# A change to a kernel

A Trainium2 kernel in raw Bass. Each change is traced through the code before it is run; then its result is given, and at the end why.

## The inputs

From the reference program:

~~~python
kernel_name = 'mk_adj_resnorm_d4_adj_r2_41ba8f'
~~~

The reference program's inputs, by name, type and shape:

~~~text
x: float32 [32, 256, 256]
adj: int32 [32, 256, 256]
L0_gnn_w: float32 [256, 256]
L0_gnn_a1: float32 [256, 1]
L0_gnn_a2: float32 [256, 1]
L1_gnn_attn_w: float32 [3, 512]
L1_gnn_attn_b: float32 [3]
L1_gnn_W1: float32 [3, 256, 1024]
L1_gnn_b1: float32 [3, 1024]
L1_gnn_W2: float32 [3, 1024, 256]
L1_gnn_b2: float32 [3, 256]
L1_gnn_g1: float32 [3, 256]
L1_gnn_beta1: float32 [3, 256]
L1_gnn_g2: float32 [3, 256]
L1_gnn_beta2: float32 [3, 256]
L2_gnn_attn_w_src: float32 [256]
L2_gnn_attn_w_dst: float32 [256]
L2_gnn_attn_b: float32 [1]
L3_gnn_W: float32 [256, 256]
L3_gnn_a: float32 [512, 1]
~~~

## The kernel

This version passes the check below. Parts that the changes do not touch are left out, as marked.

~~~python
import concourse.bass as bass
from concourse import mybir
from contextlib import ExitStack
F32 = mybir.dt.float32
F32R = mybir.dt.float32r
I32 = mybir.dt.int32
I8 = mybir.dt.int8
ALU = mybir.AluOpType
ACT = mybir.ActivationFunctionType
P = 128
GRAPHS, N, D = 32, 256, 256
PAIRS = GRAPHS // 2
T = 2 * N // P
KT = D // P
TOK = 2 * N
LAYERS, FF = 3, 1024
FT = FF // P
BLOCKS = 6
UNITS = BLOCKS * PAIRS
FFN = (1, 2, 3)
PROJ = (0, 5)
TOPK = 5
ROW_FIRST = PAIRS + 2
ROW_LAST = 4 * PAIRS - 1
AVG_FIRST = 4 * PAIRS + 2
ALPHA = (0.1, 0.2, 0.2, 0.2, 0.2, 0.2)
EPS = 1e-5
BIG = 2.0 ** 64
FFN0 = FFN[0] * PAIRS
LAST = UNITS - PAIRS
CONSTS = 13
V_ATT, V_B1, V_G1, V_BETA1, V_SRC, V_DST, V_ROWS = 0, 12, 36, 42, 48, 50, 52
def graph_stack(nc, x, adj, w0, a0_src, a0_dst, attn_w, attn_b, w1, b1, w2, b2, g1, beta1, g2, beta2,
# ... lines 34 to 37 left out
    x_outer = nc.dram_tensor("x_outer", (P, PAIRS * T, D), F32, kind="Internal").ap()
    ctx = ExitStack()
    with ctx:
        def sb(name, shape, dt=F32):
            return ctx.enter_context(nc.sbuf_tensor(name, shape, dt))
        def sem(name):
            return ctx.enter_context(nc.semaphore(name))
        state = sb("state", [P, PAIRS * T, D])
# ... lines 46 to 51 left out
        a_rows = sb("a_rows", [P, 2, D])
        wa = sb("wa", [P, 2, 2, KT])
        dst_rep = sb("dst_rep", [P, 2, KT, P])
        vec_rows = sb("vec_rows", [V_ROWS, P])
        vec = sb("vec", [P, V_ROWS])
        score_b = sb("score_b", [P, BLOCKS])
        norm_w = sb("norm_w", [P, LAYERS, 4, D])
        ident = sb("ident", [P, P])
        neg_half = sb("neg_half", [P, T])
        x_front = sb("x_front", [P, T, D])
        x_mix = sb("x_mix", [P, T, D])
        xT = sb("xT", [P, KT, TOK])
        adj_mask = sb("adj_mask", [P, T, N], I8)
        loop_mask = sb("loop_mask", [P, T, N], I8)
        masked = sb("masked", [P, T, N])
        attn = sb("attn", [P, T, N])
        attnT = sb("attnT", [P, 2, KT, N])
        y = sb("y", [P, T, D])
        values = sb("values", [P, T, D])
# ... lines 71 to 76 left out
        y2 = sb("y2", [P, T, D])
# ... lines 78 to 85 left out
        inv_sum = sb("inv_sum", [P, T])
        inv_late = sb("inv_late", [P, T])
        top_a = sb("top_a", [P, T, 8])
        top_b = sb("top_b", [P, T, 8])
        stats = [sb(f"stats{i}", [P, T, 6]) for i in range(3)]
        mean_var = [sb(f"mean_var{i}", [P, T, 2]) for i in range(3)]
        var_eps = [sb(f"var_eps{i}", [P, T]) for i in range(3)]
        rstd = [sb(f"rstd{i}", [P, T]) for i in range(3)]
        adj_in = act[:, :, :].bitcast(I32).rearrange("p a (t j) -> p (a t) j", j=N)
        hT = attn[:, :, :].rearrange("p (u a) n -> p u (a n)", u=KT)
        x_saved = values
        elu_e = y2
        elu_r = h_res
        normed_avg = h_res
        bank = [ctx.enter_context(nc.psum_tensor(f"bank{i}", [P, 512], F32)) for i in range(8)]
        TR = bank[0:2]
        ACC = bank[2:4]
        HID = bank[4:8]
        def banks(before, b):
            return (HID[2:4], HID[0], HID[1]) if before in FFN and b in FFN else (HID[0:2], HID[2], HID[3])
        consts_in = sem("consts_in")
# ... lines 107 to 110 left out
        ident_ready = sem("ident_ready")
# ... lines 112 to 126 left out
        y2_saved = sem("y2_saved")
# ... lines 128 to 132 left out
        scored = sem("scored")
        s_scored = sem("s_scored")
        projected = sem("projected")
        values_ready = sem("values_ready")
        s_summed = sem("s_summed")
        d_summed = sem("d_summed")
        s_ready = sem("s_ready")
        max_ready = sem("max_ready")
        z_ready = sem("z_ready")
        m_ready = sem("m_ready")
        bias_ready = sem("bias_ready")
        exps_done = sem("exps_done")
        weights_made = sem("weights_made")
        inv_ready = sem("inv_ready")
        top_step = sem("top_step")
        attn_ready = sem("attn_ready")
        attn_turned = sem("attn_turned")
        attnT_a = sem("attnT_a")
        attnT_d = sem("attnT_d")
        mixed = sem("mixed")
        inv_kept = sem("inv_kept")
# ... lines 154 to 161 left out
        normed = [sem(f"normed{i}") for i in range(3)]
# ... lines 163 to 165 left out
        h_ready = sem("h_ready")
# ... lines 167 to 175 left out
        outer_added = sem("outer_added")
        taken = sem("taken")
        block = ctx.enter_context(nc.Block())
        def rows(pair):
            return bass.ds(pair * T, T)
        def words(w):
            return w[:, :, :].rearrange("p k f -> p (k f)").bitcast(F32)
        def columns(b, which):
            if b in PROJ:
                return wa[:, PROJ.index(b), which, :]
            if b in FFN:
                c = V_ATT + ((b - 1) * 2 + which) * KT
                return vec[:, c:c + KT]
            c = V_DST if which else V_SRC
            return vec[:, c:c + KT]
        def proj_unit(g, b):
            return g if b == 0 else g - LAST + PAIRS
        def by_rows(g, b):
            return ROW_FIRST <= g <= ROW_LAST if isinstance(g, int) else b in FFN
        def s_unit(g, b):
            low = g < ROW_FIRST if isinstance(g, int) else b == 0
            return g if low else g - (ROW_LAST - ROW_FIRST + 1)
        def own_values(g, b):
            return b == 4 and (not isinstance(g, int) or g >= AVG_FIRST)
        def block_of(g, near):
            return near if not isinstance(g, int) else int(g // PAIRS) if 0 <= g < UNITS else None
        def y_store(g, b):
            return g - {0: 0, 4: 3 * PAIRS, 5: 3 * PAIRS}[b]
        def drive(eng, step):
            def of(g):
                return int(g // PAIRS) if 0 <= g < UNITS else None
            def straight(k):
                step(k, of(k - 1), of(k), of(k + 1), of(k + 2))
            for k in (-2, -1):
                straight(k)
            for b in range(BLOCKS):
                first = 3 if b == 0 else 1
                for p in range(first):
                    straight(b * PAIRS + p)
                with eng.Fori(first, PAIRS - 4) as p:
                    step(p + b * PAIRS, b, b, b, b)
                for p in range(PAIRS - 4, PAIRS):
                    straight(b * PAIRS + p)
        def k_is(k, n):
            return isinstance(k, int) and k == n
        def known(g, least=1):
            return not isinstance(g, int) or g >= least
        @block.sync
        def _(sp):
# ... lines 225 to 230 left out
            def load_constants():
                for base, src in ((V_ATT, attn_w.rearrange("l (r q) -> (l r) q", q=P)),
# ... lines 233 to 237 left out
                    sp.dma_start(vec_rows[base:base + src.shape[0], :], src).then_inc(consts_in, 16)
                sp.dma_start(score_b[:, 1:4], attn_b.unsqueeze(0).to_broadcast([P, LAYERS])).then_inc(consts_in, 16)
                sp.dma_start(score_b[:, 4:5], l2_b.unsqueeze(0).to_broadcast([P, 1])).then_inc(consts_in, 16)
                for i, src in enumerate((g1, beta1, g2, beta2)):
                    sp.dma_start(norm_w[:, :, i, :], src.unsqueeze(0).to_broadcast([P, LAYERS, D])).then_inc(consts_in, 16)
                sp.dma_start(y[:, 0:LAYERS, :], b2.unsqueeze(0).to_broadcast([P, LAYERS, D])).then_inc(consts_in, 16)
                sp.wait_ge(wa_ready, 1)
                load_rows(0)
            def load_rows(l):
                for i in range(2):
                    sp.dma_start(a_rows[:, i, :], attn_w[l:l + 1, i * D:(i + 1) * D].to_broadcast([P, D])).then_inc(rows_in, 16)
            def load_quarter(l, q, raw, n):
                if q < 2:
                    sp.dma_start(raw[:, :, :].rearrange("p t n -> p (t n)"), w1[l, q * P:(q + 1) * P, :])\
                        .then_inc(chunk_in[n], 16)
                else:
                    src = w2[l, (q - 2) * 4 * P:(q - 1) * 4 * P, :].rearrange("(t p) n -> p t n", p=P)
                    sp.dma_start(raw[:, :, :], src).then_inc(chunk_in[n], 16)
            def load_mask(g, b):
                if known(g):
                    sp.wait_ge(max_ready, g)
                if b == 1 and isinstance(g, int):
                    sp.wait_ge(loops_made, min(g, PAIRS))
                sp.wait_ge(edges_saved, 16 * (g - b * PAIRS + 1))
                sp.sem_inc(taken, 1)
                sp.dma_start(adj_mask[:, :, :], edges[:, rows(g - b * PAIRS), :]).then_inc(mask_in, 16)
            def load_adj(g, b):
                a = proj_unit(g, b)
                if known(a):
                    sp.wait_ge(mask_made, a)
                if b == TOPK and isinstance(g, int):
                    sp.wait_ge(act_split, FT * 3 * PAIRS)
                sp.sem_inc(taken, 1)
                sp.dma_start(adj_in, adj_t[:, rows(g - b * PAIRS), :]).then_inc(adj_loaded, 16)
            def load_x(g, b, dst, done):
                if b - 1 in FFN:
                    sp.wait_ge(y2_saved, (g - PAIRS - FFN0 + 1) * 16)
                elif b > 0:
                    sp.wait_ge(y_saved, (y_store(g - PAIRS, b - 1) + 1) * 16)
                sp.sem_inc(taken, 1)
                src = x_t if b == 0 else state
                sp.dma_start(dst[:, :, :], src[:, rows(g - b * PAIRS), :]).then_inc(done, 16)
            def load_front(g, near):
                if isinstance(g, int) and g >= UNITS:
                    return
                if by_rows(g - 1, near):
                    sp.wait_ge(d_summed, g - ROW_FIRST)
                else:
                    sp.wait_ge(x_turned, 2 * (s_unit(g - 1, near) + 1))
                sp.sem_inc(taken, 1)
                load_x(g, block_of(g, near), x_front, xs_in)
            def save_layer(g, b):
                if b == FFN[-1]:
                    sp.wait_ge(normed[2], g - b * PAIRS + 1)
                else:
                    sp.wait_ge(x_ready, g - FFN0 + 1)
                sp.sem_inc(taken, 1)
                sp.dma_start(state[:, rows(g - b * PAIRS), :], y2[:, :, :]).then_inc(y2_saved, 16)
            def load_edges(g, near):
                b = block_of(g, near)
                if b in PROJ:
                    load_adj(g, b)
                elif b is not None:
                    load_mask(g, b)
            def step(k, prev, cur, mid, front):
                if k_is(k, -2):
                    load_edges(0, 0)
                    load_front(1, 0)
                if cur in FFN and k_is(k, cur * PAIRS) and cur != FFN[0]:
                    sp.wait_ge(chunk_split, 4 * (cur - 1) + 3)
                    load_quarter(cur - 1, 3, values, 0)
                if own_values(k + 1, mid):
                    sp.wait_ge(mixed, 2 * (k + 1))
                    sp.sem_inc(taken, 1)
                    if k_is(k, AVG_FIRST - 1):
                        sp.wait_ge(outer_added, PAIRS)
                        sp.sem_inc(taken, 1)
                    sp.dma_start(values[:, :, :], state[:, rows(k + 1 - mid * PAIRS), :]).then_inc(av_in, 16)
                if mid in FFN and front is not None:
                    load_edges(k + 2, front)
                if prev in FFN and cur in FFN:
                    save_layer(k - 1, prev)
                if cur == FFN[-1]:
                    if known(k, FFN[-1] * PAIRS + 1):
                        sp.wait_ge(outer_added, k - FFN[-1] * PAIRS)
                    else:
                        sp.wait_ge(outer_saved, 16 * PAIRS)
                    if k_is(k, FFN[-1] * PAIRS):
                        sp.wait_ge(chunk_split, 4 * LAYERS)
                    sp.sem_inc(taken, 1)
                    sp.dma_start(x_saved[:, :, :], x_outer[:, rows(k - cur * PAIRS), :]).then_inc(saved_in, 16)
                next_layer = cur in FFN and mid in FFN and k_is(k, cur * PAIRS + PAIRS - 1)
                if next_layer:
                    sp.wait_ge(chunk_split, 4 * cur + 1)
# ... lines 332 to 345 left out
                if front == 0:
                    sp.wait_ge(loops_made, k + 3)
                    sp.sem_inc(taken, 1)
                    sp.dma_start(edges[:, rows(k + 2), :], loop_mask[:, :, :]).then_inc(edges_saved, 16)
                if cur not in FFN and front not in FFN and front is not None:
                    load_edges(k + 3, front)
                if cur not in FFN and mid not in FFN:
                    load_front(k + 4, front)
                if cur is not None and cur not in FFN:
                    sp.wait_ge(normed[0], k + 1)
                    sp.sem_inc(taken, 1)
                    where = rows(k - cur * PAIRS)
# ... lines 358 to 360 left out
                    else:
                        sp.dma_start(state[:, where, :], src[:, :, :]).then_inc(y_saved, 16)
                    if cur == 0:
                        sp.dma_start(x_outer[:, where, :], src[:, :, :]).then_inc(outer_saved, 16)
# ... lines 365 to 398 left out
        def _(pool):
# ... lines 400 to 402 left out
            pool.affine_select(out=ident[:, :], in_=ident[:, :], compare_op=ALU.not_equal, fill=1.0, base=0,
                               pattern=[[-1, P]], channel_multiplier=1).then_inc(ident_ready, 1)
            pool.wait_ge(ident_ready, 2)
            def rsqrt(i, n):
                pool.wait_ge(var_ready[i], n + 1)
                pool.tensor_tensor(rstd[i][:, :], var_eps[i][:, :], neg_half[:, :], ALU.pow).then_inc(rstd_ready[i], 1)
            def wide(l, i):
                return norm_w[:, l:l + 1, i, :].to_broadcast([P, T, D])
            def step(k, prev, cur, mid, front):
                if front == 0:
                    g = k + 2
                    pool.wait_ge(mask_made, g + 1)
                    if known(g):
                        pool.wait_ge(edges_saved, 16 * g)
                    pool.sem_inc(taken, 1)
                    pool.affine_select(out=loop_mask[:, :, :].rearrange("p (b i) j -> p b i j", b=2),
                                       in_=adj_mask[:, :, :].rearrange("p (b i) j -> p b i j", b=2),
                                       compare_op=ALU.not_equal, fill=0.0, base=0,
                                       pattern=[[0, 2], [P, KT], [-1, N]], channel_multiplier=1)\
                        .then_inc(loops_made, 1)
                if k_is(k, -1):
                    pool.wait_ge(consts_in, 16 * CONSTS)
                    pool.tensor_tensor(norm_w[:, :, 1, :], norm_w[:, :, 1, :], y[:, 0:LAYERS, :], ALU.add)\
                        .then_inc(bb_ready, 1)
                if prev in FFN:
                    rsqrt(1, k - 1 - FFN0)
                if cur in FFN:
                    f = k - FFN0
                    pool.wait_ge(normed[0], k + 1)
                    if known(f):
                        pool.wait_ge(y2_ready, f)
                    pool.tensor_tensor(h_res[:, :, :], y[:, :, :], wide(cur - 1, 0), ALU.mult).then_inc(res_scaled, 1)
                if prev in FFN:
                    f = k - 1 - FFN0
                    pool.wait_ge(normed[1], f + 1)
                    pool.tensor_tensor(y2[:, :, :], y2[:, :, :], wide(prev - 1, 2), ALU.mult).then_inc(x_scaled, 1)
                    pool.wait_ge(x_scaled, f + 1)
                    pool.tensor_tensor(y2[:, :, :], y2[:, :, :], wide(prev - 1, 3), ALU.add).then_inc(x_ready, 1)
                    if prev == FFN[-1]:
                        n = k - 1 - prev * PAIRS
                        pool.wait_ge(x_ready, f + 1)
                        pool.wait_ge(saved_in, 16 * (n + 1))
                        pool.tensor_tensor(y2[:, :, :], y2[:, :, :], x_saved[:, :, :], ALU.add).then_inc(outer_added, 1)
                if cur is not None and cur not in FFN:
                    rsqrt(0, k)
                if mid in FFN:
                    rsqrt(0, k + 1)
                if cur in FFN:
                    f = k - FFN0
                    pool.wait_ge(res_scaled, f + 1)
                    pool.tensor_tensor(h_res[:, :, :], h_res[:, :, :], wide(cur - 1, 1), ALU.add).then_inc(res_ready, 1)
                if prev == FFN[-1]:
                    rsqrt(2, k - 1 - prev * PAIRS)
            drive(pool, step)
        @block.scalar
        def _(act_e):
            def gelu(k, cur, ft):
                f = k - FFN0
                act_e.wait_ge(hid_done, FT * f + ft + 1)
                if ft >= 2 or known(f):
                    act_e.wait_ge(act_split, FT * f + ft - 1)
                c = V_B1 + (cur - 1) * FT + ft
                if ft >= 4 or known(f):
                    act_e.wait_ge(ff_done, FT * f + ft - 3)
                act_e.activation(act[:, ft % 2, :], HID[ft % 4][:, :], ACT.Gelu, bias=vec[:, c:c + 1])
                act_e.activation(act_hi[:, ft % 4, :], HID[ft % 4][:, :], ACT.Gelu, bias=vec[:, c:c + 1])\
                    .then_inc(act_ready, 1)
            def exps_steep(g, before):
                act_e.wait_ge(bias_ready, g + 1)
                if before in FFN:
                    act_e.wait_ge(h_ready, 2 * (g - FFN0))
                elif known(g):
                    act_e.wait_ge(attn_turned, 2 * g)
                for t in range(T):
                    act_e.activation(attn[:, t, :], masked[:, t, :], ACT.Exp, bias=exp_bias[:, 0, t:t + 1])
            def exps_flat(g, mid):
                for t in range(T):
                    last = act_e.activation(masked[:, t, :], masked[:, t, :], ACT.Exp,
                                            bias=exp_bias[:, 1, t:t + 1], scale=ALPHA[mid])
                last.then_inc(exps_done, 1)
            def elu_part(dst, func, done):
                for t in range(T):
                    last = act_e.activation(dst[:, t, :], HID[t // 2][:, (t % 2) * D:(t % 2 + 1) * D], func,
                                            scale=inv_late[:, t:t + 1])
                last.then_inc(done, 1)
            def copy_xT(g, near):
                if isinstance(g, int) and g >= UNITS or by_rows(g, near):
                    return
                before = block_of(g - 1, near)
                for u in range(KT):
                    act_e.wait_ge(x_turned, 2 * s_unit(g, near) + u + 1)
                    if known(g) and u == 0:
                        act_e.wait_ge(scored, g)
                        if not by_rows(g - 1, before):
                            act_e.wait_ge(s_scored, s_unit(g - 1, before) + 1)
                        if before in PROJ:
                            act_e.wait_ge(projected, proj_unit(g - 1, before) + 1)
                    act_e.activation(xT[:, u, :], TR[u][:, :], ACT.Copy).then_inc(xT_ready, 1)
            def step(k, prev, cur, mid, front):
                g = k + 1
                inner = cur in FFN and mid in FFN
                if cur in FFN:
                    exps_steep(g, cur)
                    exps_flat(g, mid)
                    for ft in range(4):
                        gelu(k, cur, ft)
                if k_is(k, -2):
                    copy_xT(0, 0)
                if cur in PROJ:
                    act_e.wait_ge(mixed, 2 * (k + 1))
                    act_e.wait_ge(inv_kept, y_store(k, cur) + 1)
                    if known(k):
                        act_e.wait_ge(y_ready, k)
# ... lines 516 to 527 left out
                        act_e.wait_ge(mixed, 2 * g)
                    act_e.activation(attnT[:, 0, :, :].rearrange("p a n -> p (a n)"), TR[0][:, :], ACT.Copy)\
                        .then_inc(attnT_a, 1)
                if inner:
                    gelu(k, cur, 4)
                    gelu(k, cur, 5)
                    copy_xT(k + 2, front)
                    gelu(k, cur, 6)
                    gelu(k, cur, 7)
                elif cur in FFN:
                    gelu(k, cur, 7)
                    copy_xT(k + 2, front)
                early = mid not in FFN and front is not None
                if early and cur not in FFN and front in (4, 5):
                    exps_steep(k + 2, mid)
                    exps_flat(k + 2, front)
                if mid not in FFN:
                    copy_xT(k + 3, front)
                if early and not (cur not in FFN and front in (4, 5)):
                    exps_steep(k + 2, mid)
                    if front != 0:
                        exps_flat(k + 2, front)
                if k_is(k, FFN0 - 1):
                    act_e.wait_ge(vec_ready, 1)
                if mid in FFN:
                    f = g - FFN0
                    for u in range(KT):
                        act_e.wait_ge(n_turned, 2 * f + u + 1)
                        cg, cb = V_G1 + (mid - 1) * KT + u, V_BETA1 + (mid - 1) * KT + u
                        act_e.activation(hT[:, u, :], TR[u][:, :], ACT.Identity, bias=vec[:, cb:cb + 1],
                                         scale=vec[:, cg:cg + 1]).then_inc(hT_ready, 1)
                if front in PROJ:
                    a = proj_unit(k + 2, front)
                    act_e.wait_ge(projected, a + 1)
                    if known(k + 2):
                        act_e.wait_ge(mixed, 2 * (k + 2))
                    if front == TOPK and isinstance(k, int):
                        act_e.wait_ge(outer_added, PAIRS)
                    for c in range(2):
                        act_e.activation(values[:, 2 * c:2 * c + 2, :].rearrange("p a n -> p (a n)"), ACC[c][:, :],
                                         ACT.Copy).then_inc(values_ready, 1)
# ... lines 569 to 572 left out
        def _(dve):
            dve.memset(score_b[:, 0:1], 0.0)
            dve.memset(score_b[:, 5:6], 0.0)
            def project_vectors(i):
                dve.wait_ge(wproj_in, 16 * (3 if i == 0 else 5))
                for j in range(2):
                    for c in range(KT):
                        last = dve.tensor_tensor_reduce(out=(masked, y2)[i][:, 2 * j + c, :], in0=w_proj[:, c, :], in1=a_rows[:, j, :],
                                                        scale=1.0, scalar=0.0, op0=ALU.mult, op1=ALU.add,
                                                        accum_out=wa[:, i, j, c:c + 1])
                last.then_inc(wa_ready, 1)
                dve.wait_ge(wa_ready, 2 * i + 1)
            def prepare(b):
                if b == TOPK:
                    dve.wait_ge(y2_saved, 16 * LAYERS * PAIRS)
                    project_vectors(1)
                if b >= 2:
                    dve.wait_ge(scored, (b - 1) * PAIRS)
                dve.tensor_scalar(dst_rep[:, b % 2, :, :], columns(b, 1).unsqueeze(2).to_broadcast([P, KT, P]),
                                  1.0 / BIG, None, ALU.mult).then_inc(prep_ready, 1)
# ... lines 593 to 595 left out
            def split_quarter(l, q, raw, count, n=0):
                dve.wait_ge(chunk_in[n], 16 * count)
                raw = raw[:, :, :].rearrange("p t n -> p (t n)")
                if q < 2:
                    hi, lo = w1_hi[:, q, :], w1_lo[:, q, :]
                else:
                    hi = w2_hi[:, 4 * (q - 2):4 * (q - 1), :].rearrange("p t n -> p (t n)")
                    lo = w2_lo[:, 4 * (q - 2):4 * (q - 1), :].rearrange("p t n -> p (t n)")
                dve.tensor_copy(hi, raw).then_inc(chunk_part, 1)
                dve.wait_ge(chunk_part, 4 * l + q + 1)
                dve.tensor_tensor(lo, raw, hi.bitcast(F32), ALU.subtract).then_inc(chunk_split, 1)
            def next_quarter(l, q):
                split_quarter(l, q, values, 2 + 4 * (l - 1) + q + 1)
            def layer_norm(i, n, buf):
                for t in range(T):
                    last = dve.bn_stats(stats[i][:, t, :], buf[:, t, :])
                last.then_inc(stats_done[i], 1)
                dve.wait_ge(stats_done[i], n + 1)
                dve.sem_inc(taken, 1)
                for t in range(T):
                    last = dve.bn_aggr(mean_var[i][:, t, :], stats[i][:, t, :])
                last.then_inc(moments[i], 1)
                dve.wait_ge(moments[i], n + 1)
                dve.tensor_scalar(var_eps[i][:, :], mean_var[i][:, :, 1], EPS, None, ALU.add).then_inc(var_ready[i], 1)
            def finish(i, n, buf, to=None):
                to = buf if to is None else to
                dve.wait_ge(rstd_ready[i], n + 1)
                for t in range(T):
                    last = dve.tensor_scalar(to[:, t, :], buf[:, t, :], mean_var[i][:, t, 0:1], rstd[i][:, t:t + 1],
                                             ALU.subtract, ALU.mult)
                last.then_inc(normed[i], 1)
            def scores(g, mid, s_bank, d_bank):
                if mid in PROJ:
                    a = proj_unit(g, mid)
                    dve.wait_ge(adj_loaded, 16 * (a + 1))
                    if known(g):
                        dve.wait_ge(max_ready, g)
                    if mid == 0 and known(g):
                        dve.wait_ge(loops_made, g)
                    dve.tensor_scalar(adj_mask[:, :, :], adj_in, 1.0, -1.0, ALU.is_lt, ALU.mult).then_inc(mask_made, 1)
                if by_rows(g, mid):
                    dve.wait_ge(s_summed, g + 1 - ROW_FIRST)
                else:
                    dve.wait_ge(s_scored, s_unit(g, mid) + 1)
                if known(g):
                    dve.wait_ge(bias_ready, g)
                dve.tensor_scalar(s_col[:, :], s_sum[:, :] if by_rows(g, mid) else s_bank[:, 0:T], score_b[:, mid:mid + 1], None, ALU.add).then_inc(s_ready, 1)
                if mid in PROJ:
                    dve.wait_ge(mask_made, proj_unit(g, mid) + 1)
                else:
                    dve.wait_ge(mask_in, 16 * (g - PAIRS + 1))
                dve.wait_ge(scored, g + 1)
                if known(g):
                    dve.wait_ge(attn_ready, g)
                dve.sem_inc(taken, 1)
                for t in range(T):
                    last = dve.tensor_tensor_reduce(out=masked[:, t, :], in0=d_bank[:, (t // KT) * N:(t // KT + 1) * N],
                                                    in1=adj_mask[:, t, :], scale=BIG, scalar=-3.0e38, op0=ALU.add,
                                                    op1=ALU.max, accum_out=row_max[:, t:t + 1])
                last.then_inc(max_ready, 1)
                dve.wait_ge(max_ready, g + 1)
                dve.wait_ge(s_ready, g + 1)
                dve.tensor_tensor(z_max[:, :], s_col[:, :], row_max[:, :], ALU.add).then_inc(z_ready, 1)
                dve.wait_ge(z_ready, g + 1)
                dve.scalar_tensor_tensor(out=m_col[:, :], in0=z_max[:, :], scalar=ALPHA[mid], in1=z_max[:, :],
                                         op0=ALU.mult, op1=ALU.max).then_inc(m_ready, 1)
                dve.wait_ge(m_ready, g + 1)
                if known(g):
                    dve.wait_ge(exps_done, g)
                dve.tensor_tensor(exp_bias[:, 0, :], s_col[:, :], m_col[:, :], ALU.subtract)
                dve.scalar_tensor_tensor(out=exp_bias[:, 1, :], in0=s_col[:, :], scalar=ALPHA[mid], in1=m_col[:, :],
                                         op0=ALU.mult, op1=ALU.subtract).then_inc(bias_ready, 1)
# ... lines 668 to 716 left out
            def copy_attnT(g):
                dve.wait_ge(attn_turned, 2 * g + 2)
                if known(g):
                    dve.wait_ge(mixed, 2 * g)
                dve.tensor_copy(attnT[:, 1, :, :].rearrange("p a n -> p (a n)"), TR[1][:, :]).then_inc(attnT_d, 1)
            def keep_inverse(g, b):
                dve.wait_ge(inv_ready, g + 1)
                if b in PROJ and known(g):
                    dve.wait_ge(elu_exp, proj_unit(g, b))
                dve.tensor_copy(inv_late[:, :], inv_sum[:, :]).then_inc(inv_kept, 1)
            def elu_first(g, b):
                a = proj_unit(g, b)
                dve.wait_ge(elu_pos, a + 1)
                dve.wait_ge(xm_in, 16 * (g + 1))
                dve.scalar_tensor_tensor(out=elu_r[:, :, :], in0=elu_r[:, :, :], scalar=-1.0, in1=x_mix[:, :, :],
                                         op0=ALU.add, op1=ALU.add).then_inc(elu_sum, 1)
            def residual(g, before, b):
                if before in FFN:
                    dve.wait_ge(res_scaled, g - FFN0)
                elif before == BLOCKS - 2:
                    dve.wait_ge(normed[0], g)
                elif before == BLOCKS - 1:
                    dve.wait_ge(out_saved, 16 * (g - LAST))
                elif before is not None:
                    if k_is(g, PAIRS):
                        dve.wait_ge(normed[0], g)
                    else:
                        dve.wait_ge(y_saved, 16 * g)
                        dve.wait_ge(outer_saved, 16 * g)
                if k_is(g, 0):
                    dve.wait_ge(bb_ready, 1)
                if b in PROJ:
                    a = proj_unit(g, b)
                    dve.wait_ge(elu_exp, a + 1)
                    dve.wait_ge(elu_sum, a + 1)
                    dve.scalar_tensor_tensor(out=y[:, :, :], in0=elu_e[:, :, :], scalar=1.0, in1=elu_r[:, :, :],
                                             op0=ALU.min, op1=ALU.add).then_inc(y_ready, 1)
                else:
                    if b in FFN:
                        dve.wait_ge(inv_ready, g + 1)
                    else:
                        dve.wait_ge(inv_kept, y_store(g, b) + 1)
                    inv = inv_sum if b in FFN else inv_late
                    mix_banks = banks(before, b)[0]
                    dve.wait_ge(xm_in, 16 * (g + 1))
                    for t in range(T):
                        if t % 2 == 0:
                            dve.wait_ge(mixed, 2 * g + t // 2 + 1)
                        last = dve.scalar_tensor_tensor(out=y[:, t, :], in0=mix_banks[t // 2][:, (t % 2) * D:(t % 2 + 1) * D],
                                                        scalar=inv[:, t:t + 1], in1=x_mix[:, t, :],
                                                        op0=ALU.mult, op1=ALU.add)
                    last.then_inc(y_ready, 1)
            def moments_of_y(g):
                dve.wait_ge(y_ready, g + 1)
                layer_norm(0, g, y)
            def split_h(g):
                f = g - FFN0
                for u in range(KT):
                    dve.wait_ge(hT_ready, 2 * f + u + 1)
                    if known(f) and u == 0:
                        dve.wait_ge(hid_done, FT * f)
                    dve.tensor_copy(h_hi[:, u, :], hT[:, u, :]).then_inc(h_hi_ready, 1)
                    dve.wait_ge(h_hi_ready, 2 * f + u + 1)
                    dve.tensor_tensor(h_lo[:, u, :], hT[:, u, :], h_hi[:, u, :].bitcast(F32), ALU.subtract)\
                        .then_inc(h_ready, 1)
            def split_act(k, ft):
                f = k - FFN0
                dve.wait_ge(act_ready, FT * f + ft + 1)
                if ft >= 4 or known(f):
                    dve.wait_ge(ff_done, FT * f + ft - 3)
                dve.tensor_tensor(act_lo[:, ft % 4, :], act[:, ft % 2, :], act_hi[:, ft % 4, :].bitcast(F32),
                                  ALU.subtract).then_inc(act_split, 1)
            def step(k, prev, cur, mid, front):
                if isinstance(k, int) and k % PAIRS == PAIRS - 2 and 0 < k and k // PAIRS + 1 in range(2, BLOCKS):
                    prepare(k // PAIRS + 1)
                if cur is not None and cur not in FFN:
                    keep_inverse(k, cur)
                f1 = k - 1 - FFN0
                n = k - 1 - FFN[-1] * PAIRS
                inner = cur in FFN and mid in FFN
                new_layer = cur in FFN and cur != FFN[0] and k_is(k, cur * PAIRS)
                last_unit = inner and k_is(k, cur * PAIRS + PAIRS - 1)
                s_bank, d_bank = banks(cur, mid)[1:]
                third = prev == FFN[-1] and cur in FFN
                def sum_layer():
                    dve.wait_ge(ff_done, FT * (f1 + 1))
                    dve.wait_ge(res_ready, f1 + 1)
                    if known(f1):
                        dve.wait_ge(y2_saved, 16 * f1)
                    for c in range(2):
                        last = dve.tensor_tensor(y2[:, 2 * c:2 * c + 2, :].rearrange("p a n -> p (a n)"), ACC[c][:, :],
                                                 h_res[:, 2 * c:2 * c + 2, :].rearrange("p a n -> p (a n)"), ALU.add)
                    last.then_inc(y2_ready, 1)
                def moments_of_layer():
                    dve.wait_ge(y2_ready, f1 + 1)
                    layer_norm(1, f1, y2)
                if prev in FFN and not third:
                    sum_layer()
                    moments_of_layer()
                if mid is not None:
                    weights(k + 1, mid)
                if new_layer:
                    dve.wait_ge(ff_done, FT * (k - FFN0))
                    next_quarter(cur - 1, 2)
                if cur in FFN:
                    split_act(k, 0)
                if third:
                    sum_layer()
                if cur in FFN:
                    split_act(k, 1)
                if third:
                    moments_of_layer()
                    split_act(k, 2)
                if prev in FFN:
                    finish(1, f1, y2)
                if k_is(k, 0):
                    dve.wait_ge(vec_mm, 1)
                    dve.tensor_copy(vec[:, :], TR[0][:, 0:V_ROWS]).then_inc(vec_ready, 1)
                    dve.wait_ge(vec_ready, 1)
                    prepare(1)
                if cur in PROJ:
                    elu_first(k, cur)
                elif cur is not None and cur not in FFN:
                    residual(k, prev, cur)
                if cur == TOPK:
                    residual(k, prev, cur)
                if cur in FFN and not inner:
                    for ft in range(2, 5):
                        if ft > 2 or not third:
                            split_act(k, ft)
                if mid is not None:
                    copy_attnT(k + 1)
                if inner:
                    for ft in range(2, 5):
                        if ft > 2 or not third:
                            split_act(k, ft)
                    if new_layer:
                        next_quarter(cur - 1, 3)
                    if by_rows(k + 2, front):
                        row_sums(k + 2, front)
                early = mid not in FFN and front is not None
                if early and cur not in FFN:
                    scores(k + 2, front, s_bank, d_bank)
                if cur == 0:
                    residual(k, prev, cur)
# ... lines 862 to 881 left out
                if last_unit:
                    dve.wait_ge(hid_done, FT * (k - FFN0 + 1))
                    next_quarter(cur, 0)
                if mid in FFN:
                    scores(k + 2, front, s_bank, d_bank)
                    split_h(k + 1)
                if prev == FFN[-1]:
                    dve.wait_ge(outer_added, n + 1)
                    layer_norm(2, n, y2)
                if last_unit:
                    next_quarter(cur, 1)
                if k_is(k, -1):
                    for q in range(4):
                        split_quarter(0, q, (h_res, y2)[q % 2], q // 2 + 1, q % 2)
                if prev == FFN[-1]:
                    finish(2, n, y2)
                if cur in FFN and not inner:
                    scores(k + 2, front, s_bank, d_bank)
            drive(dve, step)
        @block.tensor
        def _(pe):
            pe.wait_ge(ident_ready, 2)
            def hidden(k, ft, inner):
                f = k - FFN0
                if ft >= 4 or known(f):
# ... lines 907 to 914 left out
                for c in range(KT):
                    if ft == 0:
                        pe.wait_ge(h_ready, 2 * f + c + 1)
                    if ft == 0 and isinstance(k, int) and k % PAIRS == 0:
                        pe.wait_ge(chunk_split, 4 * (k // PAIRS - 1) + c + 1)
# ... lines 920 to 938 left out
            def turn_attn(g):
                pe.wait_ge(attn_ready, g + 1)
                for u in range(2):
                    for j in range(KT):
                        for i in range(KT):
                            last = pe.transpose(TR[u][:, (j * KT + i) * P:(j * KT + i + 1) * P],
                                                attn[:, u * KT + i, j * P:(j + 1) * P], ident[:, :])
                    last.then_inc(attn_turned, 1)
            def mix(k, g, cur, mid, u):
                if u == 0:
# ... lines 949 to 954 left out
                    if cur in FFN:
                        pe.wait_ge(act_ready, FT * (k - FFN0) + (4 if mid in FFN else 6))
                    elif cur in PROJ:
                        pe.wait_ge(elu_exp, proj_unit(k, cur) + 1)
# ... lines 959 to 998 left out
            def source_scores(k, g, cur, front, bank):
                if cur in FFN:
                    pe.wait_ge(act_ready, FT * (k - FFN0) + (FT - 1 if bank is HID[2] else 5))
                elif known(g):
                    pe.wait_ge(s_ready, g)
                for t in range(T):
                    for c in range(KT):
                        last = pe.matmul(bank[:, t:t + 1], xT[:, c, t * P:(t + 1) * P], columns(front, 0)[:, c:c + 1],
                                         start=(c == 0), stop=(c == KT - 1))
                last.then_inc(s_scored, 1)
# ... lines 1009 to 1107 left out
_INS = ['x', 'adj', 'L0_gnn_w', 'L0_gnn_a1', 'L0_gnn_a2', 'L1_gnn_attn_w', 'L1_gnn_attn_b', 'L1_gnn_W1', 'L1_gnn_b1',
        'L1_gnn_W2', 'L1_gnn_b2', 'L1_gnn_g1', 'L1_gnn_beta1', 'L1_gnn_g2', 'L1_gnn_beta2', 'L2_gnn_attn_w_src',
        'L2_gnn_attn_w_dst', 'L2_gnn_attn_b', 'L3_gnn_W', 'L3_gnn_a']
_OUTS = [((GRAPHS, N, D), 'float32')]
def kernel(**inputs):
# ... lines 1113 to 1118 left out
    for name in _INS:
        a = _np.ascontiguousarray(inputs[name])
        arrays[f"in_{name}_dram"] = a
        args.append(nc.dram_tensor(f"in_{name}_dram", a.shape, _mybir.dt.from_np(a.dtype), kind="ExternalInput").ap())
    for i, (shape, dtype) in enumerate(_OUTS):
        dt = _mybir.dt.from_np(_np.dtype(dtype))
        args.append(nc.dram_tensor(f"out_{i}_dram", shape, dt, kind="ExternalOutput").ap())
# ... lines 1126 to 1130 left out
~~~

## The check

Each version is built for the chip and then run in the instruction-level simulator with its race detector on. The run must end, and the outputs must be finite and agree with the reference within bounds. A version can fail by a data race, a semaphore race, a deadlock, NaN or inf, wrong values, a read of memory that it has not written, or a refusal by the build. The simulator fills memory that was never written with NaN and refuses most reads of bytes that still belong to an earlier tile.

## Change 1, to the kernel above

~~~diff
--- before.py
+++ after.py
@@ -58,6 +58,7 @@
         norm_w = sb("norm_w", [P, LAYERS, 4, D])
         ident = sb("ident", [P, P])
         neg_half = sb("neg_half", [P, T])
+        unused = sb("unused", [P, 1])
         x_front = sb("x_front", [P, T, D])
         x_mix = sb("x_mix", [P, T, D])
         xT = sb("xT", [P, KT, TOK])
@@ -92,7 +93,7 @@
         var_eps = [sb(f"var_eps{i}", [P, T]) for i in range(3)]
         rstd = [sb(f"rstd{i}", [P, T]) for i in range(3)]
         adj_in = act[:, :, :].bitcast(I32).rearrange("p a (t j) -> p (a t) j", j=N)
-        hT = attn[:, :, :].rearrange("p (u a) n -> p u (a n)", u=KT)
+        hT = xT
         x_saved = values
         elu_e = y2
         elu_r = h_res
@@ -141,6 +142,7 @@
         z_ready = sem("z_ready")
         m_ready = sem("m_ready")
         bias_ready = sem("bias_ready")
+        table_in = sem("table_in")
         exps_done = sem("exps_done")
         weights_made = sem("weights_made")
         inv_ready = sem("inv_ready")
@@ -292,7 +294,8 @@
                 else:
                     sp.wait_ge(x_ready, g - FFN0 + 1)
                 sp.sem_inc(taken, 1)
-                sp.dma_start(state[:, rows(g - b * PAIRS), :], y2[:, :, :]).then_inc(y2_saved, 16)
+                sp.dma_start(state[:, rows(g - b * PAIRS), :], (x_saved if b == FFN[-1] else y2)[:, :, :])\
+                    .then_inc(y2_saved, 16)
             def load_edges(g, near):
                 b = block_of(g, near)
                 if b in PROJ:
@@ -310,7 +313,7 @@
                     sp.wait_ge(mixed, 2 * (k + 1))
                     sp.sem_inc(taken, 1)
                     if k_is(k, AVG_FIRST - 1):
-                        sp.wait_ge(outer_added, PAIRS)
+                        sp.wait_ge(y2_saved, 16 * LAYERS * PAIRS)
                         sp.sem_inc(taken, 1)
                     sp.dma_start(values[:, :, :], state[:, rows(k + 1 - mid * PAIRS), :]).then_inc(av_in, 16)
                 if mid in FFN and front is not None:
@@ -319,7 +322,7 @@
                     save_layer(k - 1, prev)
                 if cur == FFN[-1]:
                     if known(k, FFN[-1] * PAIRS + 1):
-                        sp.wait_ge(outer_added, k - FFN[-1] * PAIRS)
+                        sp.wait_ge(y2_saved, 16 * (k - FFN0))
                     else:
                         sp.wait_ge(outer_saved, 16 * PAIRS)
                     if k_is(k, FFN[-1] * PAIRS):
@@ -467,11 +470,9 @@
                 act_e.activation(act[:, ft % 2, :], HID[ft % 4][:, :], ACT.Gelu, bias=vec[:, c:c + 1])
                 act_e.activation(act_hi[:, ft % 4, :], HID[ft % 4][:, :], ACT.Gelu, bias=vec[:, c:c + 1])\
                     .then_inc(act_ready, 1)
-            def exps_steep(g, before):
+            def exps_steep(g):
                 act_e.wait_ge(bias_ready, g + 1)
-                if before in FFN:
-                    act_e.wait_ge(h_ready, 2 * (g - FFN0))
-                elif known(g):
+                if known(g):
                     act_e.wait_ge(attn_turned, 2 * g)
                 for t in range(T):
                     act_e.activation(attn[:, t, :], masked[:, t, :], ACT.Exp, bias=exp_bias[:, 0, t:t + 1])
@@ -497,13 +498,13 @@
                             act_e.wait_ge(s_scored, s_unit(g - 1, before) + 1)
                         if before in PROJ:
                             act_e.wait_ge(projected, proj_unit(g - 1, before) + 1)
+                        if isinstance(g, int) and 4 * PAIRS <= g <= 4 * PAIRS + 1:
+                            act_e.wait_ge(h_ready, 2 * (g - 2 - FFN0 + 1))
                     act_e.activation(xT[:, u, :], TR[u][:, :], ACT.Copy).then_inc(xT_ready, 1)
             def step(k, prev, cur, mid, front):
                 g = k + 1
                 inner = cur in FFN and mid in FFN
                 if cur in FFN:
-                    exps_steep(g, cur)
-                    exps_flat(g, mid)
                     for ft in range(4):
                         gelu(k, cur, ft)
                 if k_is(k, -2):
@@ -534,28 +535,41 @@
                     copy_xT(k + 2, front)
                     gelu(k, cur, 6)
                     gelu(k, cur, 7)
+                    if known(k, FFN0 + 1):
+                        act_e.wait_ge(table_in, k - FFN0)
+                    act_e.activation(unused[:, :], neg_half[:, 0:1], ACT.Exp).then_inc(table_in, 1)
                 elif cur in FFN:
                     gelu(k, cur, 7)
                     copy_xT(k + 2, front)
                 early = mid not in FFN and front is not None
                 if early and cur not in FFN and front in (4, 5):
-                    exps_steep(k + 2, mid)
+                    exps_steep(k + 2)
                     exps_flat(k + 2, front)
                 if mid not in FFN:
                     copy_xT(k + 3, front)
                 if early and not (cur not in FFN and front in (4, 5)):
-                    exps_steep(k + 2, mid)
+                    exps_steep(k + 2)
                     if front != 0:
                         exps_flat(k + 2, front)
                 if k_is(k, FFN0 - 1):
                     act_e.wait_ge(vec_ready, 1)
+                    act_e.wait_ge(ident_ready, 2)
                 if mid in FFN:
                     f = g - FFN0
                     for u in range(KT):
                         act_e.wait_ge(n_turned, 2 * f + u + 1)
+                        if u == 0:
+                            if known(f):
+                                act_e.wait_ge(h_ready, 2 * f)
+                            if not by_rows(k + 2, front):
+                                act_e.wait_ge(scored, k + 3)
+                                act_e.wait_ge(s_scored, s_unit(k + 2, front) + 1)
                         cg, cb = V_G1 + (mid - 1) * KT + u, V_BETA1 + (mid - 1) * KT + u
                         act_e.activation(hT[:, u, :], TR[u][:, :], ACT.Identity, bias=vec[:, cb:cb + 1],
                                          scale=vec[:, cg:cg + 1]).then_inc(hT_ready, 1)
+                if mid in FFN:
+                    exps_steep(k + 2)
+                    exps_flat(k + 2, front)
                 if front in PROJ:
                     a = proj_unit(k + 2, front)
                     act_e.wait_ge(projected, a + 1)
@@ -797,11 +811,12 @@
                 new_layer = cur in FFN and cur != FFN[0] and k_is(k, cur * PAIRS)
                 last_unit = inner and k_is(k, cur * PAIRS + PAIRS - 1)
                 s_bank, d_bank = banks(cur, mid)[1:]
-                third = prev == FFN[-1] and cur in FFN
                 def sum_layer():
                     dve.wait_ge(ff_done, FT * (f1 + 1))
                     dve.wait_ge(res_ready, f1 + 1)
-                    if known(f1):
+                    if prev == FFN[-1] and not k_is(k, FFN[-1] * PAIRS + 1):
+                        dve.wait_ge(normed[2], n)
+                    elif known(f1):
                         dve.wait_ge(y2_saved, 16 * f1)
                     for c in range(2):
                         last = dve.tensor_tensor(y2[:, 2 * c:2 * c + 2, :].rearrange("p a n -> p (a n)"), ACC[c][:, :],
@@ -810,7 +825,7 @@
                 def moments_of_layer():
                     dve.wait_ge(y2_ready, f1 + 1)
                     layer_norm(1, f1, y2)
-                if prev in FFN and not third:
+                if prev in FFN:
                     sum_layer()
                     moments_of_layer()
                 if mid is not None:
@@ -820,13 +835,7 @@
                     next_quarter(cur - 1, 2)
                 if cur in FFN:
                     split_act(k, 0)
-                if third:
-                    sum_layer()
-                if cur in FFN:
                     split_act(k, 1)
-                if third:
-                    moments_of_layer()
-                    split_act(k, 2)
                 if prev in FFN:
                     finish(1, f1, y2)
                 if k_is(k, 0):
@@ -842,14 +851,12 @@
                     residual(k, prev, cur)
                 if cur in FFN and not inner:
                     for ft in range(2, 5):
-                        if ft > 2 or not third:
-                            split_act(k, ft)
+                        split_act(k, ft)
                 if mid is not None:
                     copy_attnT(k + 1)
                 if inner:
                     for ft in range(2, 5):
-                        if ft > 2 or not third:
-                            split_act(k, ft)
+                        split_act(k, ft)
                     if new_layer:
                         next_quarter(cur - 1, 3)
                     if by_rows(k + 2, front):
@@ -894,7 +901,7 @@
                     for q in range(4):
                         split_quarter(0, q, (h_res, y2)[q % 2], q // 2 + 1, q % 2)
                 if prev == FFN[-1]:
-                    finish(2, n, y2)
+                    finish(2, n, y2, x_saved)
                 if cur in FFN and not inner:
                     scores(k + 2, front, s_bank, d_bank)
             drive(dve, step)
~~~

### Trace

**Step 1. The hunks, in order.**
- `unused` [P, 1] F32 is added: 4 bytes per partition.
- `hT` changes from a view of `attn` to `xT`, [P, 2, 512].
- Semaphore `table_in` is added.
- `save_layer` stores `x_saved` (that is, `values`) instead of `y2` for block 3.
- The first `own_values` load waits on `y2_saved` 768 instead of `outer_added` 16.
- The `x_saved` load waits on `y2_saved` instead of `outer_added`.
- `exps_steep` loses its `h_ready` branch. `copy_xT` gains an `h_ready` wait for units 64 and 65.
- The exps move from the head of step k+1 to the tail of step k. A dummy Exp into `unused` is added, with `ident_ready` waited at k=15. The hT copy gains waits on `h_ready`, `scored` and `s_scored`.
- `third` is removed; `sum_layer` and `moments_of_layer` return to the head of the step. The `y2` guard in `sum_layer` is rewritten.
- `finish(2, ...)` writes to `x_saved`.

**Step 2. hT in xT: who else holds those bytes?** The hT copies run for `mid in FFN`, k=15..62, writing units 16..63. Units 18..63 are `by_rows`, so `copy_xT` returns for them. At k=15 `xT` holds unit 17, copied at k=14 by `copy_xT(k + 3)`. The new lines wait for `scored` 18 and `s_scored` 18, which covers its printed readers. From f=1 on, `h_ready` 2*f means the earlier `split_h` has read the buffer. At k=62, `copy_xT(64)` waits `h_ready` 2*(64-2-16+1)=94, so unit 62 (f=46) has been split. The hT of unit 63 then waits `scored` 65 and `s_scored` 19, where s_unit(64)=18. At k=63, `copy_xT(65)` waits `h_ready` 96, and f=47 gives 2*48. These counts agree. `target_scores` is left out.

**Step 3. Can the moved exps deadlock?** At step k the ACT queue now waits `bias_ready` k+3 after the hT copies. DVE gives it in `scores(k + 2, ...)`, which stands before `split_h(k + 1)`. That `scores` waits `exps_done` k+2, given by the exps of unit k+1 at the tail of step k-1. The new `scored` wait before hT needs PE's scores of unit 17 or 64. DVE already consumed those before `split_h`, so they precede `h_ready`. No cycle appears in the printed lines.

The set of units is unchanged: the old code did unit k+1 for k=16..63 (17..64), and the new code does k+2 for k=15..62 (17..64).

**Step 4. Is attn free when the exps write it?** `attn_turned` 2*g says that PE has transposed unit g-1, and `turn_attn` itself waited `attn_ready`. hT no longer lives there, so the dropped `h_ready` wait guarded nothing that remains.

**Step 5. The dummy Exp.** It runs at inner steps k=16..62. At k=17 it waits `table_in` 1, given at k=16; at k=62 it waits 46, with 46 given by k=61. Successive writes of `unused` are therefore ordered. `neg_half` is read by ACT after `ident_ready` 2, the same value after which Pool uses it for `rsqrt`; its write is in the lines left out. A [P, 1] fp32 SBUF operand is legal for ScalarE. The space total cannot be formed, and the growth is tiny.

**Step 6. x_saved as the target of finish.** For unit 48, n=0, Pool adds `x_saved` into `y2` and raises `outer_added` 1. DVE waits `outer_added` n+1 before `layer_norm(2, ...)` and then writes `x_saved`, so Pool's read is past. SP stores it after `normed[2]` 1. At k=49 SP waits `y2_saved` 16*(49-16)=528, all 33 stores, before it reloads `x_saved`. At k=65 the `values` load waits 768, all 48 stores. The store for k=64 lies in lines left out, but the count requires it. This buffer is guarded.

**Step 7. y2 in sum_layer.** The new guard is:
`if prev == FFN[-1] and not k_is(k, FFN[-1] * PAIRS + 1): dve.wait_ge(normed[2], n)`, else `dve.wait_ge(y2_saved, 16 * f1)`.

For units from 49 on, the last reader of the old `y2` is DVE's own `finish(2, n-1)`, because the store now takes `x_saved`. Thus k=50 has n=1 and waits `normed[2]` 1, which is right. The exception is k=49. Unit 48 is to be written over unit 47 there, and unit 47 belongs to block 2, so `save_layer(47, 2)` still stores `y2` by DMA. That case needs `y2_saved` 16*32=512, and the `k_is(k, 49)` test is meant to select it.

Is k an int at 49? `drive` has `first = 3 if b == 0 else 1`. For b=3 only p=0, k=48, is straight. Then `with eng.Fori(first, PAIRS - 4) as p: step(p + b * PAIRS, b, b, b, b)` covers p=1..11, k=49..59, with k a register expression. `k_is` returns `isinstance(k, int) and k == n`, which is False there. No int step ever has k=49. The loop body is built once, with `prev` = 3 and the test False, so it emits only the `normed[2]` wait. On its first trip n = 49-1-48 = 0, and that wait is met at once. The `y2_saved` 512 wait is never emitted.

**Step 8. Does anything else order the store of unit 47 before this write?** At k=48 SP runs `save_layer(47, 2)`: it waits `x_ready` 32 and starts the DMA out of `y2`. It then waits `outer_saved`, `chunk_split` 12 and other values, and its printed lines do not wait for that store at this step. The `load_x` waits at these steps ask for `y2_saved` (g-31)*16; g=52 gives 336, far under 512. SP first asks for a larger value, 528, at k=49 after `save_layer(48, 3)`, which needs `normed[2]` 1 and hence comes after the very `sum_layer` in question.

DVE at k=48 ran `sum_layer` for unit 47 with `y2_saved` 16*31. At k=49 it waits `ff_done` 264, `res_ready` 33 and `normed[2]` 0; `ff_done` comes from PE and `res_ready` from Pool's work on `h_res`. Neither, as printed, passes on completion of the store. Pool's `x_ready` 32 orders only the start of the DMA.

The Trainium skill's page on DMA says that the ordering a kernel author has is the completion semaphore, reached in full. Here no printed wait takes it. DVE's write of `y2` and the DMA read of `y2` are unordered, whatever the usual timing. Before the change, `known(f1)` held for the register and gave `y2_saved` 16*32.

**Step 9. Remaining places.** Without `third`, `split_act` runs for 0, 1, then 2..4 in every FFN step, so no index is lost. `sum_layer` at the head waits `ff_done` of the previous unit, as in blocks 1 and 2. At k=64, an int with `prev` 3, n=15 and `normed[2]` 15 is the right count.

**Step 10. Weighing.** The hT move, the exps, the dummy Exp and `x_saved` close in the printed lines. The lost `y2_saved` 512 wait is certain in the built program, since k=49 exists only inside the loop. The values would probably still be right, because unit 48's feed-forward is long beside the store. A race detector should flag the `y2` write against the DMA read. The forecast is a data race, unless a line left out supplies the order.

Verdict before the run: it fails with a data race (chance of passing: 8 in 100).

### Result

The version failed with a data race.

~~~text
RaceCondition: Single-core race (core 0)
WRITE(y2) without proper synchronization with prior op READ(y2) that updates y2_saved to 512, but this WRITE only waited on y2_saved >= 496. The prior op is SDMA packets on HWDGE queue of SP (qSPDynamicHW) engines 0,1,2,3,4,5,6,7,8,9,10,11,12,13,14,15 (#265 on engine 0).
Prior Instruction I-619 :  SP DMACopy out=[dt.float32@state_set+15360:[[16384, 128], [1, 1024]]] in=[dt.float32@y2_set:[[1024, 128], [1, 1024]]] queue=qSPDynamicHW mode=Copy oob_is_err=True cce_op=AluOpType.bypass single_packet=False ant_dge_precooked=False  update:S[y2_saved]+=16
Current Instruction I-5981 : DVE TensorTensor wait:S[normed2]>=R[DVE_tmp_5978] out=[dt.float32@y2_set:[[1024, 128], [1, 512]]] in=[dt.float32@bank2_set:[[512, 128], [1, 512]], dt.float32@h_res_set:[[1024, 128], [1, 512]]] op=AluOpType.add 
~~~

## Trying a fix

Steps 7 and 8 found it: I-5981 is k=49's DVE write, I-619 the store of unit 47; 496 is k=48's wait, 512 the missing one. The same slip hides 768 at `k_is(k, AVG_FIRST - 1)`: k=65 is also a loop trip, contrary to step 6. Both waits become unconditional there.

~~~diff
--- before.py
+++ after.py
@@ -313,7 +313,6 @@
                     sp.wait_ge(mixed, 2 * (k + 1))
                     sp.sem_inc(taken, 1)
-                    if k_is(k, AVG_FIRST - 1):
-                        sp.wait_ge(y2_saved, 16 * LAYERS * PAIRS)
-                        sp.sem_inc(taken, 1)
+                    sp.wait_ge(y2_saved, 16 * LAYERS * PAIRS)
+                    sp.sem_inc(taken, 1)
                     sp.dma_start(values[:, :, :], state[:, rows(k + 1 - mid * PAIRS), :]).then_inc(av_in, 16)
                 if mid in FFN and front is not None:
@@ -815,5 +814,6 @@
                     dve.wait_ge(ff_done, FT * (f1 + 1))
                     dve.wait_ge(res_ready, f1 + 1)
-                    if prev == FFN[-1] and not k_is(k, FFN[-1] * PAIRS + 1):
+                    if prev == FFN[-1]:
+                        dve.wait_ge(y2_saved, 16 * (FFN[-1] * PAIRS - FFN0))
                         dve.wait_ge(normed[2], n)
                     elif known(f1):
~~~

At k=49 DVE now waits for 512; the increment to 528 follows `normed[2]` 1 and so follows that wait, leaving no semaphore race. At k=65 SP waits for 768, the final count, before overwriting `values`; the last store is likely issued at k=64. No space is added. The remaining risk is a fault in left-out lines, such as another reader of `xT`, that the early race hid. Chance of passing: 84 in 100.

The patched version passed the check.

The run confirms that the two waits together pass the check; it was not run on a chip. The patch cures the fault. Later trips repeat waits that are already met, so the `y2` hunk forbids only the overlap of `sum_layer` at k=49 with the store of unit 47, which is the race itself. The `values` hunk was not tested alone and is not proven necessary. That the last store is issued at k=64 is a guess at left-out lines.

## Why change 1 failed

The deciding rule is the Trainium skill's DMA page: the ordering available is the completion semaphore's full count. A branch on `k_is` cannot supply that wait for a trip of this kernel's `Fori` (p=1..11 in block 3), because that loop body is built once with a k that is no int. In the kernel before the change, `if known(f1)` held for the register and emitted the `y2_saved` wait inside the loop. A chip has the same unordered pair; whether its timing corrupts the stored rows was not run.

The trace in hindsight. The forecast was right, and steps 7 and 8 decided it. One clause of step 7 is too wide: in block 3 the steps k=60..63 are straight too, not only k=48, but k=49 stays in the loop all the same.

Step 6 is wrong where it says "At k=65 the `values` load waits 768". In block 4 only k=64 is straight ahead of the loop, so k=65 is its first trip and `k_is(k, AVG_FIRST - 1)` is False. That wait was not emitted, so "This buffer is guarded" did not follow. Step 1, where it says that the first `own_values` load waits for 768, and step 10, where it counts `x_saved` as closed in the printed lines, share the mistake. The run stopped at the earlier race, and no run shows whether left-out lines order this pair.

Step 8's bound through `load_x` with g=52 supposes a front load whose call for these steps is left out. The "unless a line left out supplies the order" of step 10 is settled: nothing did. Step 10's view that values would "probably still be right" is a guess, not run. Steps 2 and 5 rest partly on lines left out (`target_scores`, the write of `neg_half`); the patched version keeps those lines and passes.

To carry over. When a change gives one particular unit its own wait through a test that holds only for a Python int, check against the loop driver that this unit is unrolled, and otherwise trace which branch the loop body is built with. Do the same for every such test that the change relies on, those that stood there before included.
